# A change to a kernel

A Trainium2 kernel in raw Bass. Each change is traced through the code before it is run; then its result is given, and at the end why.

## The inputs

From the reference program:

~~~python
kernel_name = 'mk_decoder_postln_d1_seqx_r4_6bf86f'
~~~

The reference program's inputs, by name, type and shape:

~~~text
x: float32 [16, 100, 512]
ctx_512: float32 [16, 361, 128]
L0_attn_Wq: float32 [512, 512]
L0_attn_bq: float32 [512]
L0_attn_Wk: float32 [128, 512]
L0_attn_bk: float32 [128]
L0_attn_Wv: float32 [128, 512]
L0_attn_bv: float32 [128]
L0_attn_Wo: float32 [512, 512]
L0_attn_bo: float32 [512]
L0_xattn_Wq: float32 [512, 512]
L0_xattn_Wkv_expand: float32 [1024, 128]
L0_xattn_Wout: float32 [512, 512]
L0_ffn_gate_w: float32 [8, 512]
L0_ffn_expert_w: float32 [8, 512, 512]
L0_ffn_expert_b: float32 [8, 512]
~~~

## The kernel

This version passes the check below. Parts that the changes do not touch are left out, as marked.

~~~python
from contextlib import ExitStack
import concourse.bass as bass
from concourse import mybir
F32 = mybir.dt.float32
F32R = mybir.dt.float32r
U32 = mybir.dt.uint32
ALU = mybir.AluOpType
ACT = mybir.ActivationFunctionType
AX_X = mybir.AxisListType.X
B, T, D, P = 16, 100, 512, 128
KC = D // P
HQ, HKV, HD = 32, 8, 16
J = HQ // HKV
XH, XD = 16, 32
XC = 4
KVW = HKV * HD
QKW = D + KVW
QKVW = D + 2 * KVW
E = 8
EPS = 1e-5
# ... lines 21 to 27 stand in the diff
LO = 32
def build_decoder(nc, x, xT, ctxT, w_qkv, b_qkv, w_o, b_o, w_xkv, w_xq, w_xo, w_gate, w_exp, b_exp,
                  rope_cos, rope_sin, ident_c, select_c, causal_c, causal_t_c, expert_ids_c, out):
    with ExitStack() as ctx:
        def sb(name, shape, dt=F32, stack=ctx):
# ... lines 33 to 37 left out
        const_ready = sem("const_ready")
# ... lines 39 to 53 left out
        roped_cos = sem("roped_cos")
# ... lines 55 to 93 left out
        xqt_high = sem("xqt_high")
        xqt_split = sem("xqt_split")
# ... lines 96 to 102 left out
        stx_done = sem("stx_done")
        expx_done = sem("expx_done")
        pvx_done = sem("pvx_done")
        xrecip_done = sem("xrecip_done")
# ... lines 107 to 154 left out
        banks = ctx.enter_context(nc.psum_tensor("banks", [P, 8, 512], F32))
        PJ = [banks[:, 0, :], banks[:, 1, :]]
        PT = [banks[:, 2, :], banks[:, 3, :]]
        PU = [banks[:, 4, :], banks[:, 5, :]]
        PO = [banks[:, 6, :], banks[:, 7, :]]
        TB = [banks[:, i, :] for i in (2, 3, 0, 1)]
# ... lines 161 to 180 left out
        ident_r = sb("ident_r", [P, P], F32R)
        minus_half = sb("minus_half", [T, 1])
        eps_col = sb("eps_col", [T, 1])
        def three_passes(out, a_hi, a_lo, b_hi, b_lo, first=True, last=True):
            nc.tensor.matmul(out, a_hi, b_hi, start=first, stop=False)
            nc.tensor.matmul(out, a_hi, b_lo, start=False, stop=False)
            return nc.tensor.matmul(out, a_lo, b_hi, start=False, stop=last)
        with ExitStack() as attn:
            def asb(name, shape, dt=F32):
                return sb(name, shape, dt, attn)
            weights = [("qkv", w_qkv, KC, QKVW), ("o", w_o, KC, D), ("xkv", w_xkv, 1, 2 * D),
                       ("xq", w_xq, KC, D), ("xo", w_xo, KC, D)]
# ... lines 193 to 195 left out
            landing, at = {}, 0
            for n, _, kc, m in weights:
                if at + kc * m > B * D:
                    at = 0
                landing[n] = w_landing[:, at:at + kc * m].rearrange("p (c m) -> p c m", c=kc)
# ... lines 201 to 212 stand in the diff
            xT_hi = asb("xT_hi", [P, KC, T], F32R)
            xT_lo = asb("xT_lo", [P, KC, T], F32R)
            qk = asb("qk", [T, QKW])
            rot_c = asb("rot_c", [T, QKW])
            rot_s = asb("rot_s", [T, QKW])
            q_parts = asb("q_parts", [T, HQ, 2, HD], F32R)
            k_parts = asb("k_parts", [T, 2, HKV, 2, HD], F32R)
            qT = asb("qT", [P, 2, J, T], F32R)
            kT = asb("kT", [P, 2, 2, 4, T], F32R)
            v_wide = asb("v_wide", [T, 2, 4, VPITCH])
# ... lines 223 to 229 stand in the diff
            norms = asb("norms", [T, 2, 10])
            (stats, moments, var_eps, rstd), (ystats, ymoments, yvar_eps, yrstd) = (
                (norms[:, n, 0:6], norms[:, n, 6:8], norms[:, n, 8:9], norms[:, n, 9:10]) for n in range(2))
            x1 = asb("x1", [T, D])
# ... lines 234 to 237 left out
            x1T_hi = asb("x1T_hi", [P, KC, T], F32R)
            x1T_lo = asb("x1T_lo", [P, KC, T], F32R)
            xq_tok = asb("xq_tok", [T, D])
            xk_oT = asb("xk_oT", [P, D])
# ... lines 242 to 253 stand in the diff
            summed_y = rot_c[:, 0:D]
            oxT_hi = asb("oxT_hi", [P, KC, T], F32R)
            oxT_lo = asb("oxT_lo", [P, KC, T], F32R)
            def chunked(src):
# ... lines 258 to 266 left out
            with nc.Block() as block:
                @block.sync
                def _(sp):
# ... lines 270 to 284 left out
                    for dst, src in ((ident, ident_c), (bias_qkv, b_qkv), (cos_t, rope_cos), (sin_t, rope_sin),
                                     (bias_o, b_o), (select_in, select_c), (causal_in, causal_c), (causal_t_in, causal_t_c)):
# ... lines 287 to 292 left out
                    load_weight("xo", w_xo)
                    def step(it, self_, cross, outp, more):
# ... lines 295 to 300 left out
                def _(act):
                    def copy(dst, src):
                        return nc.scalar.activation(dst, src, ACT.Copy)
                    def split_weight(n):
                        act.wait_ge(w_loaded[n], 16)
                        copy(w_hi[n][:], landing[n]).then_inc(w_high, 1)
                    def split_x(b):
                        act.wait_ge(xT_loaded, 16 * b + 16)
                        act.wait_ge(kv_done, b)
                        copy(xT_hi[:], xT_in[:]).then_inc(x_high, 1)
                    def copy_kT(b):
                        act.wait_ge(kt_done, b + 1)
                        for strip in range(4):
                            rows = slice(32 * strip, 32 * strip + 32)
                            copy(kT[rows, :, :, strip, :], PO[0][rows, 0:4 * T].rearrange("p (s h t) -> p s h t", s=2, h=2))\
                                .then_inc(kt_read, 1)
                    def high_qk(b):
                        act.wait_ge(roped, b + 1)
                        copy(q_parts[:, :, 0, :], qk[:, 0:D].rearrange("t (h d) -> t h d", d=HD))\
                            .then_inc(q_high, 1)
                        for dup in range(2):
                            copy(k_parts[:, 0, :, dup, :], qk[:, D:QKW].rearrange("t (h d) -> t h d", d=HD))\
                                .then_inc(k_high, 1)
                    split_x(0)
                    split_weight("qkv")
                    act.wait_ge(const_loaded, 16 * 8)
                    copy(ident_r[:], ident[:]).then_inc(const_ready, 1)
                    copy(select[:], select_in[:]).then_inc(const_ready, 1)
# ... lines 329 to 335 stand in the diff
                        if self_:
                            for n in range(2):
                                act.wait_ge(qt_done, 2 * b + n + 1)
                                copy(qT[:, n], PJ[n][:, 0:4 * T]).then_inc(qt_read, 1)
                        if cross:
                            act.wait_ge(x1t_done, c + 1)
                            copy(x1T_hi[:], PO[1][:, 0:KC * T]).then_inc(x1t_high, 1)
                            act.wait_ge(xk_done, c + 1)
                            copy(xk_tok[:], PU[1][0:T, :]).then_inc(xk_copied, 1)
                            act.wait_ge(xv_done, c + 1)
                            copy(xv_wide[:, :, 0:XD], PJ[1][0:T, :].rearrange("t (h d) -> t h d", d=XD))\
                                .then_inc(xv_copied, 1)
                        if self_:
                            act.wait_ge(ctx_loaded, 16 * b + 16)
                            copy(cT_hi[:], cT_in[:]).then_inc(c_high, 1)
                        if more:
                            split_x(b + 1)
                        if cross:
                            act.wait_ge(xq_done, c + 1)
                            copy(xq_tok[:], PJ[0][0:T, :]).then_inc(xq_copied, 1)
                        if outp:
                            act.wait_ge(cross_norm, 4 * y + 4)
# ... lines 358 to 364 stand in the diff
                            act.wait_ge(mt_done, b + 1)
                            copy(maxT[:], PO[1][:, 0:J * T]).then_inc(mt_read, 1)
                        for u in range(HKV):
                            if self_:
# ... lines 369 to 371 left out
                                elif outp:
                                    act.wait_ge(pvx_done, 4 * it - 7 + u)
                                nc.scalar.activation(probs[:, u % 4], PU[u % 2][0:T, 0:J * T], ACT.Exp,
                                                     scale=SELF_SCALE).then_inc(exp_done, 1)
                            if u == 4 and cross:
                                if outp:
                                    act.wait_ge(yres_added, c)
                                copy(x1_old[:], x1[:]).then_inc(x1_kept, 1)
                        if cross:
                            act.wait_ge(mxt_done, c + 1)
                            copy(xmaxT[:], PJ[1][:, 0:XC * T]).then_inc(mxt_read, 1)
# ... lines 383 to 387 left out
                        for i in range(XC):
# ... lines 389 to 392 left out
                            if i == 1 and self_:
                                act.wait_ge(self_norm, 2 * b + 2)
                                copy(oT_hi[:], oT[:]).then_inc(ot_high, 1)
                            if cross:
                                act.wait_ge(stx_done, 4 * c + i + 1)
                                if self_:
                                    act.wait_ge(pv_done, 8 * b + 4 + i + 1)
                                else:
                                    act.wait_ge(pvx_done, 4 * c + i - 3)
                                nc.scalar.activation(probs[:, i], PU[i % 2][0:T, 0:XC * T], ACT.Exp,
                                                     scale=CROSS_SCALE).then_inc(expx_done, 1)
                    pipeline(act, step)
                @block.gpsimd
                def _(pool):
                    def split_x(b):
                        pool.wait_ge(x_high, b + 1)
# ... lines 409 to 415 stand in the diff
                    nc.gpsimd.memset(xv_wide[:], 1.0).then_inc(const_ready, 1)
                    nc.gpsimd.memset(kT[:].bitcast(F32), 0.0).then_inc(const_ready, 1)
                    nc.gpsimd.memset(minus_half[:], -0.5).then_inc(const_ready, 1)
                    nc.gpsimd.memset(eps_col[:], EPS).then_inc(const_ready, 1)
                    def rotate(b, cross_before, outp_before):
                        pool.wait_ge(k_ready, b + 1)
                        if cross_before:
# ... lines 423 to 429 stand in the diff
                                                    qk[:, D:QKW].rearrange("t (h d) -> t h d", d=HD),
                                                    k_parts[:, 0, :, dup, :].bitcast(F32), ALU.subtract)\
# ... lines 432 to 438 stand in the diff
                        if self_:
                            pool.wait_ge(xin_loaded, 16 * b + 16)
                            pool.wait_ge(res_added, b)
                            nc.gpsimd.tensor_tensor(xres[:], xin[:], bias_o[:], ALU.add).then_inc(xres_ready, 1)
# ... lines 443 to 468 left out
                def _(dve):
                    v = nc.vector
                    def low_part(dst, src, hi):
                        return v.tensor_tensor(dst, src, hi.bitcast(F32), ALU.subtract)
                    def split_weight(n):
# ... lines 474 to 480 stand in the diff
                        v.tensor_tensor(qk[:, 0:D], PJ[0][0:T, :], bias_qkv[:, 0:D], ALU.add)\
                            .then_inc(q_ready, 1)
                        dve.wait_ge(kv_done, b + 1)
                        v.tensor_tensor(qk[:, D:QKW], PJ[1][0:T, 0:KVW], bias_qkv[:, D:QKW], ALU.add)\
                            .then_inc(k_ready, 1)
                        v.tensor_tensor(v_wide[:, :, :, 0:HD],
                                        PJ[1][0:T, KVW:2 * KVW].rearrange("t (a h d) -> t a h d", a=2, d=HD),
                                        bias_qkv[:, QKW:QKVW].rearrange("t (a h d) -> t a h d", a=2, d=HD),
                                        ALU.add).then_inc(kv_ready, 1)
                        dve.wait_ge(q_ready, b + 1)
# ... lines 491 to 500 stand in the diff
                        v.tensor_tensor(qk[:], rot_c[:], rot_s[:], ALU.add).then_inc(roped, 1)
                    def low_q(b):
                        dve.wait_ge(q_high, b + 1)
                        low_part(q_parts[:, :, 1, :], qk[:, 0:D].rearrange("t (h d) -> t h d", d=HD),
                                 q_parts[:, :, 0, :]).then_inc(q_split, 1)
                    def cross_reciprocals(half, first, last):
                        cols = slice(first * T, last * T)
                        v.reciprocal(xrecip[:, cols], PT[half][:, cols]).then_inc(xrecip_done, 1)
                    def cross_normalise(i):
                        at = 64 * (i % 2)
                        v.tensor_tensor(oxT[XD * i:XD * i + XD, :], PT[i // 2][at:at + XD, 0:XC * T],
                                        xrecip[at + XD:at + 2 * XD, :], ALU.mult).then_inc(cross_norm, 1)
                    rotate(0, False)
                    low_q(0)
                    def step(it, self_, cross, outp, more):
                        b, c, y = it, it - 1, it - 2
                        if outp:
                            dve.wait_ge(pvx_done, 4 * y + 4)
                            dve.wait_ge(cross_norm, 4 * y + 2)
                            cross_reciprocals(1, 0, 2)
                        for g in range(HKV):
                            if g == 0 and cross:
                                dve.wait_ge(x1t_high, c + 1)
                                low_part(x1T_lo[:], PO[1][:, 0:KC * T].rearrange("p (c t) -> p c t", c=KC), x1T_hi[:])\
                                    .then_inc(x1t_split, 1)
                            if self_:
                                dve.wait_ge(s_done, 8 * b + g + 1)
                                col = 32 * (g % 4) + g // 4
                                v.reduce_max(row_max[:, :, col], PU[g % 2][0:T, 0:J * T].rearrange("q (j k) -> q j k", j=J),
                                             AX_X).then_inc(s_max, 1)
                            if g < 2 and outp:
                                cross_reciprocals(1, g + 2, g + 3)
                            if g == 2 and outp:
                                dve.wait_ge(xrecip_done, XRECIPS * y + XRECIPS)
                                cross_normalise(2)
# ... lines 536 to 544 stand in the diff
                        if outp:
                            dve.wait_ge(wxo_done, y + 1)
                            dve.wait_ge(x1_kept, y + 1)
# ... lines 548 to 561 stand in the diff
                                v.tensor_scalar(x2[:, y, :], summed_y[:], ymoments[:, 0:1], yrstd[:], ALU.subtract, ALU.mult)\
                                    .then_inc(x2_ready, 1)
                        if self_:
                            for half in range(2):
                                dve.wait_ge(pv_done, 8 * b + 4 * half + 4)
# ... lines 567 to 571 left out
                                v.tensor_tensor(oT[64 * half:64 * half + 64, :], PO[half][0:P // 2, 0:J * T], recip[:],
                                                ALU.mult).then_inc(self_norm, 1)
# ... lines 574 to 578 left out
                        if self_:
                            dve.wait_ge(ot_high, b + 1)
                            low_part(oT_lo[:], oT[:].rearrange("p (c t) -> p c t", c=KC), oT_hi[:]).then_inc(ot_split, 1)
                        if more:
                            rotate(b + 1, cross)
                        if cross:
# ... lines 585 to 595 stand in the diff
                            if more:
                                dve.wait_ge(roped, b + 2)
# ... lines 598 to 608 stand in the diff
                                dve.wait_ge(x1_kept, b)
                            v.tensor_scalar(x1[:], summed[:], moments[:, 0:1], rstd[:], ALU.subtract, ALU.mult)\
                                .then_inc(x1_ready, 1)
# ... lines 612 to 618 stand in the diff
                @block.tensor
                def _(pe):
                    mm = nc.tensor.matmul
                    def transposed(bank, tok):
                        for k in range(KC):
                            last = nc.tensor.transpose(bank[:, k * T:(k + 1) * T], tok[:, k * P:(k + 1) * P], ident[0:T, 0:T])
                        return last
                    def project_chunk(out, a_hi, a_lo, n, k, cols=slice(0, D)):
                        return three_passes(out, a_hi[:, k, :], a_lo[:, k, :], w_hi[n][:, k, cols], w_lo[n][:, k, cols],
                                            k == 0, k == KC - 1)
                    def project_qkv(k):
                        last_q = project_chunk(PJ[0][0:T, :], xT_hi, xT_lo, "qkv", k)
                        last_kv = project_chunk(PJ[1][0:T, 0:2 * KVW], xT_hi, xT_lo, "qkv", k, slice(D, QKVW))
                        if k == KC - 1:
                            last_q.then_inc(q_done, 1)
                            last_kv.then_inc(kv_done, 1)
                    def transpose_k(b):
                        pe.wait_ge(k_split, 2 * b + 2)
                        parts = k_parts[:].rearrange("t s h u d -> t (s h u d)")
                        for m in range(4):
# ... lines 639 to 645 stand in the diff
                    for k in range(KC):
                        project_qkv(k)
                    transpose_k(0)
                    def step(it, self_, cross, outp, more):
                        b, c, y = it, it - 1, it - 2
                        if self_:
# ... lines 652 to 654 left out
                            for n in range(2):
                                for m in range(4):
                                    last = mm(PJ[n][:, m * T:(m + 1) * T], parts[:, (4 * n + m) * P:(4 * n + m + 1) * P],
                                              ident_r[0:T, 0:T], start=True, stop=True)
                                last.then_inc(qt_done, 1)
                        if cross:
# ... lines 661 to 665 left out
                            three_passes(PU[1][0:T, :], cT_hi[:], cT_lo[:], w_hi["xkv"][:, 0, 0:D], w_lo["xkv"][:, 0, 0:D])\
                                .then_inc(xk_done, 1)
                        for g in range(HKV):
                            if g == 1 and cross:
                                if self_:
                                    pe.wait_ge(qt_read, 2 * b + 2)
                                three_passes(PJ[1][0:T, :], cT_hi[:], cT_lo[:], w_hi["xkv"][:, 0, D:2 * D],
# ... lines 673 to 675 left out
                            if self_:
# ... lines 677 to 680 left out
                                if g == 1 and cross:
# ... lines 682 to 684 left out
                                for j in range(J):
                                    last = mm(PU[g % 2][0:T, j * T:(j + 1) * T], qT[:, gh, j, :], kT[:, 0, gh, g % 4, :],
                                              start=True, stop=True)
                                last.then_inc(s_done, 1)
                            if cross and 1 <= g <= KC:
                                if g == 1:
                                    pe.wait_ge(x1t_split, c + 1)
                                last = project_chunk(PJ[0][0:T, :], x1T_hi, x1T_lo, "xq", g - 1)
                                if g == KC:
                                    last.then_inc(xq_done, 1)
                        if cross:
                            pe.wait_ge(xv_copied, c + 1)
                            pe.wait_ge(xq_copied, c + 1)
                            transposed(PJ[1], xq_tok).then_inc(xqt_done, 1)
                            transposed(PO[0], xk_tok).then_inc(xkt_done, 1)
                        if self_:
                            pe.wait_ge(s_max, 8 * b + 8)
                            for j in range(J):
                                last = mm(PO[1][:, j * T:(j + 1) * T], row_max[:, j, :], ident_r[0:T, 0:T], start=True, stop=True)
                            last.then_inc(mt_done, 1)
                        if outp:
                            if isinstance(it, int) and it == 2:
                                pe.wait_ge(w_ready, w_order["xo"] + 1)
                            pe.wait_ge(oxt_split, y + 1)
                            for k in range(KC):
# ... lines 710 to 721 stand in the diff
                            gh, bank = g // 4, PU[g % 2][0:T, 0:J * T]
                            mm(bank, select[:, g:g + 1].to_broadcast([P, T]), maxT[:], start=True, stop=False)
                            mm(bank, kT[:, 0, gh, g % 4, :], qT[:, gh], start=False, stop=False)
                            mm(bank, kT[:, 1, gh, g % 4, :], qT[:, gh], start=False, stop=True)\
                                .then_inc(st_done, 1)
                        def values(g):
                            pe.wait_ge(exp_done, 8 * b + g + 1)
                            stationary = v_wide[:, g // 4].rearrange("k h n -> k (h n)")[:, (g % 4) * P:(g % 4 + 1) * P]
                            mm(PO[g // 4][:, 0:J * T], stationary, probs[:, g % 4].rearrange("k j q -> k (j q)"),
                               start=(g % 4 == 0), stop=(g % 4 == 3)).then_inc(pv_done, 1)
                        if self_:
# ... lines 733 to 739 stand in the diff
                                scores_t(g)
                            if cross and g <= XC:
                                cross_scores(g - 1)
                            if self_:
# ... lines 744 to 750 stand in the diff
                            values(HKV - 1)
                        if more:
# ... lines 753 to 771 stand in the diff
                        if more:
                            for k in range(KC):
                                project_qkv(k)
                        if cross:
                            if outp:
                                pe.wait_ge(yres_added, y + 1)
                            cross_values(0)
                            cross_scores_t(1)
# ... lines 780 to 785 left out
                        if cross:
                            cross_values(1)
                            cross_scores_t(2)
                        if self_:
                            for k in range(KC // 2, KC):
                                last = project_chunk(PO[1][0:T, :], oT_hi, oT_lo, "o", k)
                            last.then_inc(wo_done, 1)
                        if more:
                            transpose_k(b + 1)
                        if cross:
                            cross_scores_t(3)
                            cross_values(2)
                            cross_values(3)
# ... lines 799 to 826 left out
        with nc.Block() as block:
# ... lines 828 to 846 left out
            def _(act):
                def copy(dst, src):
                    return nc.scalar.activation(dst, src, ACT.Copy)
                def high_expert(e):
                    act.wait_ge(ew_loaded[e], 16)
                    copy(ew_hi[e][:], ew_in[e][:]).then_inc(ew_high, 1)
                def logits_copy(g):
                    act.wait_ge(gate_done, g + 1)
                    copy(logits[:, g * GB:(g + 1) * GB], PT[0][0:T, 0:GB * E].rearrange("t (b e) -> t b e", b=GB))\
# ... lines 856 to 858 left out
                def gates_copy(g):
                    act.wait_ge(gt_done, g + 1)
                    copy(gT_hi[:, g], PT[1][0:E, 0:GT]).then_inc(gt_high, 1)
                for b in range(0, B, 2):
                    act.wait_ge(t2_done, b + 1)
                    copy(x2T[:, b // GB, b % GB], TB[b % 4][:, 0:KC * T]).then_inc(t2_even, 1)
# ... lines 865 to 869 left out
                def group(tg):
                    for e in range(E):
                        act.wait_ge(scaled, tg * E + e + 1)
                        copy(xg_hi[e % 2][:], xg_in[e % 2][:]).then_inc(xg_high, 1)
                        if isinstance(tg, int):
# ... lines 875 to 880 left out
                            if e == 4:
                                act.wait_ge(eb_loaded, 16)
                                copy(eb_hi[0:E], eb_in).then_inc(eb_high, 1)
                                copy(eb_hi[LO:LO + E], eb_in).then_inc(eb_high, 1)
# ... lines 885 to 910 left out
            def _(dve):
                v = nc.vector
                def route(g):
                    at = slice(g * GB, (g + 1) * GB)
# ... lines 915 to 925 left out
                    for r in range(2):
                        v.tensor_tensor(pick[:, r, at], ids[:].unsqueeze(1).to_broadcast([T, GB, E]),
                                        top_atf[:, at, r].unsqueeze(2).to_broadcast([T, GB, E]), ALU.is_equal)\
# ... lines 929 to 934 left out
                    v.tensor_tensor(share[:, 1, at], ex[:, at], share[:, 0, at], ALU.mult).then_inc(top_step, 1)
                    dve.wait_ge(top_step, 8 * g + 6)
                    for r in range(2):
                        v.tensor_tensor(pick[:, r, at], pick[:, r, at], share[:, r, at].unsqueeze(2).to_broadcast([T, GB, E]),
                                        ALU.mult).then_inc(top_step, 1)
                    dve.wait_ge(top_step, 8 * g + 8)
                    v.tensor_tensor(gates[:, at], pick[:, 0, at], pick[:, 1, at], ALU.add).then_inc(gates_ready, 1)
                def low_gates(g):
                    dve.wait_ge(gt_high, g + 1)
                    v.tensor_tensor(gT_lo[:, g], PT[1][0:E, 0:GT], gT_hi[:, g].bitcast(F32), ALU.subtract)\
# ... lines 945 to 951 left out
                def scale(tg, e, fill=False):
# ... lines 953 to 956 left out
                    v.tensor_tensor(xg_in[s][:], x2T[:, tg].rearrange("p b c t -> p c b t"),
                                    PJ[s][:, 0:GT].rearrange("p (b t) -> p b t", b=GB).unsqueeze(1)
                                    .to_broadcast([P, KC, GB, T]), ALU.mult).then_inc(scaled, 1)
# ... lines 960 to 968 left out
                        v.tensor_tensor(sumT[:, oc].rearrange("p (b t) -> p b t", b=GB),
                                        PY[oc][:, 0:GT].rearrange("p (b t) -> p b t", b=GB), x2T[:, tg, :, oc, :], ALU.add)\
                            .then_inc(summed_t, 1)
                def normalise(tg, pair):
# ... lines 973 to 979 stand in the diff
                        dve.wait_ge(fin_rstd, tg * GB + i + 1)
                        dve.wait_ge(fin_free[i], 16 * (tg + 1))
                        v.tensor_scalar(fin[:, i, :], PT[i % 2][0:T, :], fmoments[:, i, 0:1], frstd[:, i:i + 1],
                                        ALU.subtract, ALU.mult).then_inc(fin_ready, 1)
# ... lines 984 to 1004 left out
            def _(pe):
                mm = nc.tensor.matmul
                def gate_logits(g):
                    for b in range(g * GB, (g + 1) * GB):
                        for k in range(KC):
                            last = mm(PT[0][0:T, (b % GB) * E:(b % GB) * E + E], x2T[:, g, b % GB, k, :], gate_in[:, k, :],
                                      start=k == 0, stop=k == KC - 1)
                    last.then_inc(gate_done, 1)
                def transpose_gates(g):
                    pe.wait_ge(gates_ready, g + 1)
                    for i in range(GB):
                        last = nc.tensor.transpose(PT[1][0:E, i * T:(i + 1) * T], gates[:, g * GB + i, :], ident[0:T, 0:T])
                    last.then_inc(gt_done, 1)
                for b in range(B):
# ... lines 1019 to 1023 left out
                    for k in range(KC):
                        last = nc.tensor.transpose(TB[b % 4][:, k * T:(k + 1) * T], x2[:, b, k * P:(k + 1) * P], ident[0:T, 0:T])
                    last.then_inc(t2_done, 1)
# ... lines 1027 to 1032 left out
                def spread_gates(tg, e, fill=False):
                    if not fill:
                        pe.wait_ge(scaled, tg * E + e - 1)
                    mm(PJ[e % 2][:, 0:GT], spread[:, e:e + 1].to_broadcast([P, P]), gT[:, tg], start=True, stop=True)\
                        .then_inc(gb_done, 1)
                def expert(tg, e):
# ... lines 1039 to 1042 left out
                    for oc in range(KC):
                        cols, acc = slice(oc * P, (oc + 1) * P), PY[oc][:, 0:GT]
                        if e == 0 and not first:
                            pe.wait_ge(summed_t, (tg - 1) * KC + oc + 1)
                        if e == E - 1:
                            if first and oc == 0:
                                pe.wait_ge(eb_split, 2)
                            mm(acc, eb_hi[:, cols], gT[:, tg], start=False, stop=False)
                            mm(acc, eb_lo[:, cols], gT[:, tg], start=False, stop=False)
                        for k in range(KC):
                            last = three_passes(acc, ew_hi[e][:, k, cols], ew_lo[e][:, k, cols], xg_hi[e % 2][:, k], xg_lo[e % 2][:, k],
                                                e == 0 and k == 0, e == E - 1 and k == KC - 1)
                        if oc == KC - 1:
                            last.then_inc(xg_used, 1)
                        elif e == E - 1:
                            last.then_inc(y_done, 1)
                def back(tg, pair):
                    for i in (2 * pair, 2 * pair + 1):
# ... lines 1061 to 1064 left out
                        for k in range(KC):
                            last = nc.tensor.transpose(PT[i % 2][0:T, k * P:(k + 1) * P], sumT[:, k, i * T:(i + 1) * T], ident[:])
                        last.then_inc(yt_done, 1)
# ... lines 1068 to 1101 left out
def kernel(x, ctx_512, L0_attn_Wq, L0_attn_bq, L0_attn_Wk, L0_attn_bk, L0_attn_Wv, L0_attn_bv, L0_attn_Wo, L0_attn_bo,
           L0_xattn_Wq, L0_xattn_Wkv_expand, L0_xattn_Wout, L0_ffn_gate_w, L0_ffn_expert_w, L0_ffn_expert_b):
    import numpy as np
    import concourse.bacc as bacc
    from concourse.bass_utils import run_bass_kernel_spmd
    def q_order(w):
        return w.reshape(2, 4, J, HD, -1).transpose(0, 2, 1, 3, 4).reshape(D, -1)
    def x_order(w):
        return w.reshape(4, XC, XD, -1).transpose(1, 0, 2, 3).reshape(D, -1)
    def rows(v):
        return np.broadcast_to(np.asarray(v)[None, :], (T, v.shape[0]))
    x, ctx = np.asarray(x), np.asarray(ctx_512)
    wq, bq = q_order(np.asarray(L0_attn_Wq)), q_order(np.asarray(L0_attn_bq)[:, None])[:, 0]
    wkv = np.asarray(L0_xattn_Wkv_expand)
# ... lines 1116 to 1124 stand in the diff
        "xT": x.reshape(B * T, D).T,
        "ctxT": ctx[:, :T, :].reshape(B * T, P).T,
        "w_qkv": np.concatenate([wq, np.asarray(L0_attn_Wk), np.asarray(L0_attn_Wv)]).T,
        "b_qkv": rows(np.concatenate([bq, np.asarray(L0_attn_bk), np.asarray(L0_attn_bv)])),
        "w_o": np.asarray(L0_attn_Wo).T.reshape(HKV, J, HD, D).transpose(1, 0, 2, 3).reshape(D, D),
        "b_o": rows(L0_attn_bo),
        "w_xkv": np.concatenate([x_order(wkv[:D]), wkv[D:]]).T,
        "w_xq": x_order(np.asarray(L0_xattn_Wq)).T,
        "w_xo": x_order(np.asarray(L0_xattn_Wout).T),
# ... lines 1134 to 1145 stand in the diff
    nc = bacc.Bacc("TRN2", target_bir_lowering=False, num_devices=1)
    args = [nc.dram_tensor(k, v.shape, mybir.dt.from_np(v.dtype), kind="ExternalInput").ap() for k, v in arrays.items()]
    args.append(nc.dram_tensor("out", (B, T, D), F32, kind="ExternalOutput").ap())
    build_decoder(nc, *args)
    r = run_bass_kernel_spmd(nc, [arrays], core_ids=[0])
    return r.results[0]["out"]
~~~

## The check

Each version is built for the chip and then run in the instruction-level simulator with its race detector on. The run must end, and the outputs must be finite and agree with the reference within bounds. A version can fail by a data race, a semaphore race, a deadlock, NaN or inf, wrong values, a read of memory that it has not written, or a refusal by the build. The simulator fills memory that was never written with NaN and refuses most reads of bytes that still belong to an earlier tile.

## Change 1, to the kernel above

~~~diff
--- before.py
+++ after.py
@@ -21,7 +21,7 @@
 SELF_SCALE = HD ** -0.5
 CROSS_SCALE = XD ** -0.5
 VPITCH = P + HD
-XRECIPS = 6
+XRECIPS = 5
 GB = 4
 NG = B // GB
 GT = GB * T
@@ -201,12 +201,12 @@
                 at += kc * m
             bias_qkv = asb("bias_qkv", [T, QKVW])
             bias_o = asb("bias_o", [T, D])
-            cos_t = asb("cos_t", [T, QKW])
-            sin_t = asb("sin_t", [T, QKW])
-            causal = asb("causal", [T, XC, T], F32R)
-            causal_t = asb("causal_t", [T, XC, T], F32R)
-            select_in = asb("select_in", [P, HKV])
-            select = asb("select", [P, HKV], F32R)
+            cos_t = asb("cos_t", [T, HD])
+            sin_t = asb("sin_t", [T, HD])
+            causal = asb("causal", [T, T], F32R)
+            causal_t = asb("causal_t", [T, T], F32R)
+            select_in = asb("select_in", [P, HKV + XC])
+            select = asb("select", [P, HKV + XC], F32R)
             xin = asb("xin", [T, D])
             xres = asb("xres", [T, D])
             xT_in = asb("xT_in", [P, KC, T])
@@ -223,7 +223,7 @@
             row_max = asb("row_max", [T, J, P], F32R)
             maxT = asb("maxT", [P, J * T], F32R)
             probs = asb("probs", [T, 4, J, T])
-            causal_in, causal_t_in = probs[:, 0], probs[:, 1]
+            causal_in, causal_t_in = probs[:, 0, 0], probs[:, 1, 0]
             summed = rot_s[:, 0:D]
             oT_hi = asb("oT_hi", [P, KC, T], F32R)
             oT_lo = asb("oT_lo", [P, KC, T], F32R)
@@ -242,12 +242,11 @@
             xk_tok = xk_oT[0:T, :]
             oT = xk_oT[:, 0:J * T]
             xv_wide = asb("xv_wide", [T, XH, 2 * XD])
-            xqT_hi = asb("xqT_hi", [P, XC, T], F32R)
-            xqT_lo = asb("xqT_lo", [P, XC, T], F32R)
+            xqT_hi = asb("xqT_hi", [P, XC, 4, T], F32R)
+            xqT_lo = asb("xqT_lo", [P, XC, 4, T], F32R)
             xkT_hi = asb("xkT_hi", [P, XC, T], F32R)
             xkT_lo = asb("xkT_lo", [P, XC, T], F32R)
-            xrow_max = asb("xrow_max", [T, XC, P], F32R)
-            xmaxT = asb("xmaxT", [P, XC * T], F32R)
+            xrow_max, xmaxT = row_max, maxT
             xrecip = asb("xrecip", [P, XC * T])
             recip = xrecip[0:P // 2, :]
             oxT = asb("oxT", [P, XC * T])
@@ -329,7 +328,7 @@
                     copy(causal[:], causal_in).then_inc(const_ready, 1)
                     copy(causal_t[:], causal_t_in).then_inc(const_ready, 1)
                     high_qk(0)
-                    act.wait_ge(const_ready, 11)
+                    act.wait_ge(const_ready, 12)
                     copy_kT(0)
                     def step(it, self_, cross, outp, more):
                         b, c, y = it, it - 1, it - 2
@@ -358,7 +357,10 @@
                             copy(oxT_hi[:], oxT[:]).then_inc(oxt_high, 1)
                         if cross:
                             act.wait_ge(xqt_done, c + 1)
-                            copy(xqT_hi[:], PJ[1][:, 0:XC * T]).then_inc(xqt_high, 1)
+                            for strip in range(4):
+                                rows = slice(32 * strip, 32 * strip + 32)
+                                copy(xqT_hi[rows, :, strip, :], PJ[1][rows, 0:XC * T].rearrange("p (c t) -> p c t", c=XC))\
+                                    .then_inc(xqt_high, 1)
                             act.wait_ge(xkt_done, c + 1)
                             copy(xkT_hi[:], PO[0][:, 0:XC * T]).then_inc(xkt_high, 1)
                         if self_:
@@ -409,7 +411,8 @@
                         nc.gpsimd.tensor_tensor(xT_lo[:], xT_in[:], xT_hi[:].bitcast(F32), ALU.subtract)\
                             .then_inc(x_split, 1)
                     nc.gpsimd.memset(row_max[:].bitcast(F32), 0.0).then_inc(const_ready, 1)
-                    nc.gpsimd.memset(xrow_max[:].bitcast(F32), 0.0).then_inc(const_ready, 1)
+                    nc.gpsimd.memset(xqT_hi[:].bitcast(F32), 0.0).then_inc(const_ready, 1)
+                    nc.gpsimd.memset(xqT_lo[:].bitcast(F32), 0.0).then_inc(const_ready, 1)
                     nc.gpsimd.memset(v_wide[:], 0.0).then_inc(zeroed, 1)
                     pool.wait_ge(zeroed, 1)
                     nc.gpsimd.memset(v_wide[:, :, :, P // 2:P // 2 + HD], 1.0).then_inc(const_ready, 1)
@@ -423,7 +426,9 @@
                             pool.wait_ge(roped, b)
                         if outp_before:
                             pool.wait_ge(x2_ready, b - 2)
-                        nc.gpsimd.tensor_tensor(rot_c[:], qk[:], cos_t[:], ALU.mult).then_inc(roped_cos, 1)
+                        nc.gpsimd.tensor_tensor(rot_c[:].rearrange("t (h d) -> t h d", d=HD), qk[:].rearrange("t (h d) -> t h d", d=HD),
+                                                cos_t[:].unsqueeze(1).to_broadcast([T, HQ + HKV, HD]), ALU.mult)\
+                            .then_inc(roped_cos, 1)
                         for dup in range(2):
                             pool.wait_ge(k_high, 2 * b + dup + 1)
                             nc.gpsimd.tensor_tensor(k_parts[:, 1, :, dup, :],
@@ -432,7 +437,7 @@
                                 .then_inc(k_split, 1)
                     split_x(0)
                     pool.wait_ge(const_loaded, 16 * 8)
-                    pool.wait_ge(const_ready, 11)
+                    pool.wait_ge(const_ready, 12)
                     rotate(0, False, False)
                     def step(it, self_, cross, outp, more):
                         b, c, y = it, it - 1, it - 2
@@ -474,7 +479,7 @@
                         dve.wait_ge(w_high, w_order[n] + 1)
                         low_part(w_lo[n][:], landing[n], w_hi[n][:]).then_inc(w_ready, 1)
                     split_weight("qkv")
-                    dve.wait_ge(const_ready, 11)
+                    dve.wait_ge(const_ready, 12)
                     dve.wait_ge(const_loaded, 16 * 8)
                     def rotate(b, x1_before):
                         dve.wait_ge(q_done, b + 1)
@@ -491,10 +496,10 @@
                         dve.wait_ge(k_ready, b + 1)
                         if x1_before:
                             dve.wait_ge(x1_ready, b - 1)
-                        halves = [t.rearrange("t (h s d) -> t h s d", s=2, d=HD // 2)
-                                  for t in (rot_s[:], qk[:], sin_t[:])]
+                        halves = [t.rearrange("t (h s d) -> t h s d", s=2, d=HD // 2) for t in (rot_s[:], qk[:])]
                         for s in range(2):
-                            v.tensor_tensor(halves[0][:, :, s], halves[1][:, :, 1 - s], halves[2][:, :, s],
+                            sines = sin_t[:, s * HD // 2:(s + 1) * HD // 2].unsqueeze(1).to_broadcast([T, HQ + HKV, HD // 2])
+                            v.tensor_tensor(halves[0][:, :, s], halves[1][:, :, 1 - s], sines,
                                             ALU.mult).then_inc(roped_sin, 1)
                         dve.wait_ge(roped_sin, 2 * b + 2)
                         dve.wait_ge(roped_cos, b + 1)
@@ -536,9 +541,11 @@
                             if g == 3 and outp:
                                 cross_normalise(3)
                         if cross:
-                            dve.wait_ge(xqt_high, c + 1)
-                            low_part(xqT_lo[:], PJ[1][:, 0:XC * T].rearrange("p (c t) -> p c t", c=XC), xqT_hi[:])\
-                                .then_inc(xqt_split, 1)
+                            for strip in range(4):
+                                rows = slice(32 * strip, 32 * strip + 32)
+                                dve.wait_ge(xqt_high, 4 * c + strip + 1)
+                                low_part(xqT_lo[rows, :, strip, :], PJ[1][rows, 0:XC * T].rearrange("p (c t) -> p c t", c=XC),
+                                         xqT_hi[rows, :, strip, :]).then_inc(xqt_split, 1)
                             dve.wait_ge(xkt_high, c + 1)
                             low_part(xkT_lo[:], PO[0][:, 0:XC * T].rearrange("p (c t) -> p c t", c=XC), xkT_hi[:])\
                                 .then_inc(xkt_split, 1)
@@ -548,14 +555,14 @@
                             v.tensor_tensor(summed_y[:], PT[0][0:T, :], x1_old[:], ALU.add).then_inc(yres_added, 1)
                             dve.wait_ge(yres_added, y + 1)
                             v.bn_stats(ystats[:], summed_y[:]).then_inc(ystats_done, 1)
-                            dve.wait_ge(const_ready, 11)
+                            dve.wait_ge(const_ready, 12)
                             dve.wait_ge(ystats_done, y + 1)
                             v.bn_aggr(ymoments[:], ystats[:]).then_inc(ymom_done, 1)
                         for i in range(XC):
                             if cross:
                                 dve.wait_ge(sx_done, 4 * c + i + 1)
                                 bank = (PJ[0], PT[1])[i % 2]
-                                v.reduce_max(xrow_max[:, :, 32 * i], bank[0:T, 0:XC * T].rearrange("q (c k) -> q c k", c=XC),
+                                v.reduce_max(xrow_max[:, i].rearrange("q (h r) -> q h r", h=XC)[:, :, 2], bank[0:T, 0:XC * T].rearrange("q (c k) -> q c k", c=XC),
                                              AX_X).then_inc(sx_max, 1)
                             if i == 1 and outp:
                                 dve.wait_ge(yrstd_done, y + 1)
@@ -585,11 +592,9 @@
                             dve.wait_ge(pvx_done, 4 * c + 2)
                             if self_:
                                 dve.wait_ge(self_norm, 2 * b + 2)
-                            cross_reciprocals(0, 0, 1)
+                            cross_reciprocals(0, 0, 2)
                         if more:
                             low_q(b + 1)
-                        if cross:
-                            cross_reciprocals(0, 1, 3)
                         if self_:
                             dve.wait_ge(wo_done, b + 1)
                             dve.wait_ge(xres_ready, b + 1)
@@ -598,11 +603,9 @@
                             v.tensor_tensor(summed[:], PO[1][0:T, :], xres[:], ALU.add).then_inc(res_added, 1)
                             dve.wait_ge(res_added, b + 1)
                             v.bn_stats(stats[:], summed[:]).then_inc(stats_done, 1)
-                            dve.wait_ge(const_ready, 11)
+                            dve.wait_ge(const_ready, 12)
                             dve.wait_ge(stats_done, b + 1)
                             v.bn_aggr(moments[:], stats[:]).then_inc(mom_done, 1)
-                        if cross:
-                            cross_reciprocals(0, 3, 4)
                         if self_:
                             dve.wait_ge(rstd_done, b + 1)
                             if cross:
@@ -612,7 +615,9 @@
                         if cross:
                             if outp:
                                 dve.wait_ge(oxt_split, c)
-                            dve.wait_ge(xrecip_done, XRECIPS * c + 3)
+                            dve.wait_ge(pvx_done, 4 * c + 4)
+                            cross_reciprocals(0, 2, 4)
+                            dve.wait_ge(xrecip_done, XRECIPS * c + 2)
                             cross_normalise(0)
                             cross_normalise(1)
                     pipeline(dve, step)
@@ -639,7 +644,7 @@
                             last = mm(PO[0][:, m * T:(m + 1) * T], parts[:, m * P:(m + 1) * P], ident_r[0:T, 0:T],
                                       start=True, stop=True)
                         last.then_inc(kt_done, 1)
-                    pe.wait_ge(const_ready, 11)
+                    pe.wait_ge(const_ready, 12)
                     pe.wait_ge(const_loaded, 16 * 8)
                     pe.wait_ge(w_ready, w_order["qkv"] + 1)
                     pe.wait_ge(x_split, 1)
@@ -710,12 +715,13 @@
                                 last = project_chunk(PT[0][0:T, :], oxT_hi, oxT_lo, "xo", k)
                             last.then_inc(wxo_done, 1)
                         def cross_scores(i):
-                            rows, bank = slice(32 * i, 32 * i + 32), (PJ[0], PT[1])[i % 2]
+                            bank = (PJ[0], PT[1])[i % 2]
                             if i >= 2:
                                 pe.wait_ge(sx_max, 4 * c + i - 1)
-                            mm(bank[0:T, 0:XC * T], ident_r[0:T, 0:T], causal[:], start=True, stop=False)
+                            mm(bank[0:T, 0:XC * T].rearrange("q (h k) -> q h k", h=XC), ident_r[0:T, 0:T],
+                               causal[:].unsqueeze(1).to_broadcast([T, XC, T]), start=True, stop=False)
                             for h in range(XC):
-                                last = mm(bank[0:T, h * T:(h + 1) * T], xqT_hi[rows, h, :], xkT_hi[rows, h, :],
+                                last = mm(bank[0:T, h * T:(h + 1) * T], xqT_hi[:, h, i, :], xkT_hi[:, h, :],
                                           start=False, stop=h == XC - 1)
                             last.then_inc(sx_done, 1)
                         def scores_t(g):
@@ -733,7 +739,7 @@
                             pe.wait_ge(mt_read, b + 1)
                             scores_t(0)
                         if cross:
-                            pe.wait_ge(xqt_split, c + 1)
+                            pe.wait_ge(xqt_split, 4 * c + 4)
                             pe.wait_ge(xkt_split, c + 1)
                         for g in range(1, HKV):
                             if self_:
@@ -744,7 +750,7 @@
                                 values(g - 1)
                         if cross:
                             pe.wait_ge(sx_max, 4 * c + 4)
-                            for h in range(XC):
+                            for h in range(4):
                                 last = mm(PJ[1][:, h * T:(h + 1) * T], xrow_max[:, h, :], ident_r[0:T, 0:T], start=True, stop=True)
                             last.then_inc(mxt_done, 1)
                         if self_:
@@ -753,19 +759,18 @@
                             pe.wait_ge(x_split, b + 2)
                         if cross:
                             pe.wait_ge(mxt_read, c + 1)
-                        def cross_scores_t(i):
-                            rows, bank = slice(32 * i, 32 * i + 32), PU[i % 2][0:T]
-                            mm(bank[:, 0:XC * T], ident_r[0:T, 0:T], causal_t[:], start=True, stop=False)
-                            mm(bank[:, 0:XC * T], select[:, i:i + 1].to_broadcast([P, T]), xmaxT[:], start=False, stop=False)
-                            for h in range(XC):
-                                last = three_passes(bank[:, h * T:(h + 1) * T], xkT_hi[rows, h, :], xkT_lo[rows, h, :],
-                                                    xqT_hi[rows, h, :], xqT_lo[rows, h, :], False, h == XC - 1)
-                            last.then_inc(stx_done, 1)
-                        def cross_values(i):
-                            pe.wait_ge(expx_done, 4 * c + i + 1)
-                            for h in range(XC):
-                                last = mm(PT[i // 2][64 * (i % 2):64 * (i % 2) + 64, h * T:(h + 1) * T],
-                                          xv_wide[:, XC * i + h, :], probs[:, i, h, :], start=True, stop=True)
+                        def cross_scores_t(n):
+                            bank = PU[n % 2][0:T, 0:XC * T].rearrange("k (s q) -> k s q", s=4)
+                            mm(bank, ident_r[0:T, 0:T], causal_t[:].unsqueeze(1).to_broadcast([T, XC, T]), start=True, stop=False)
+                            bank = PU[n % 2][0:T, 0:XC * T]
+                            mm(bank, select[:, HKV + n:HKV + n + 1].to_broadcast([P, T]), xmaxT[:], start=False, stop=False)
+                            three_passes(bank, xkT_hi[:, n, :], xkT_lo[:, n, :], xqT_hi[:, n], xqT_lo[:, n], False, True)\
+                                .then_inc(stx_done, 1)
+                        def cross_values(n):
+                            pe.wait_ge(expx_done, 4 * c + n + 1)
+                            for i in range(4):
+                                last = mm(PT[i // 2][64 * (i % 2):64 * (i % 2) + 64, n * T:(n + 1) * T],
+                                          xv_wide[:, XC * i + n, :], probs[:, n, i, :], start=True, stop=True)
                             last.then_inc(pvx_done, 1)
                         if cross:
                             cross_scores_t(0)
@@ -973,7 +978,7 @@
                     for i in (2 * pair, 2 * pair + 1):
                         dve.wait_ge(yt_done, tg * GB + i + 1)
                         v.bn_stats(fstats[:, i, :], PT[i % 2][0:T, :]).then_inc(fin_stats, 1)
-                        dve.wait_ge(const_ready, 11)
+                        dve.wait_ge(const_ready, 12)
                         dve.wait_ge(fin_stats, tg * GB + i + 1)
                         v.bn_aggr(fmoments[:, i, :], fstats[:, i, :]).then_inc(fin_mom, 1)
                     for i in (2 * pair, 2 * pair + 1):
@@ -1116,9 +1121,11 @@
     inv_freq = (1.0 / 10000.0 ** (np.arange(0, HD, 2, dtype=np.float32) / HD)).astype(np.float32)
     ang = np.arange(T, dtype=np.float32)[:, None] * inv_freq[None, :]
     cos, sin = np.cos(ang), np.sin(ang)
-    select = np.zeros((P, HKV), np.float32)
+    select = np.zeros((P, HKV + XC), np.float32)
     for g in range(HKV):
         select[32 * (g % 4) + g // 4, g] = -1.0
+    for n in range(XC):
+        select[32 * n + 2, HKV + n] = -1.0
     causal = np.where(np.arange(T)[None, :] <= np.arange(T)[:, None], 0.0, -1e30).astype(np.float32)
     arrays = {
         "x": x,
@@ -1134,12 +1141,12 @@
         "w_gate": np.asarray(L0_ffn_gate_w).T,
         "w_exp": np.asarray(L0_ffn_expert_w),
         "b_exp": np.asarray(L0_ffn_expert_b),
-        "rope_cos": np.tile(np.concatenate([cos, cos], 1), (1, QKW // HD)),
-        "rope_sin": np.tile(np.concatenate([-sin, sin], 1), (1, QKW // HD)),
+        "rope_cos": np.concatenate([cos, cos], 1),
+        "rope_sin": np.concatenate([-sin, sin], 1),
         "ident": np.eye(P, dtype=np.float32),
         "select": select,
-        "causal": np.broadcast_to(causal[:, None, :], (T, XC, T)),
-        "causal_t": np.broadcast_to(causal.T[:, None, :], (T, XC, T)),
+        "causal": causal,
+        "causal_t": causal.T,
         "expert_ids": np.broadcast_to(np.arange(E, dtype=np.float32)[None, :], (T, E)),
     }
     arrays = {f"in_{k}": np.ascontiguousarray(v) for k, v in arrays.items()}
~~~

### Trace

1. Hunks in order.
   - `XRECIPS` 6 to 5.
   - `cos_t`/`sin_t` shrink to [T,16], `causal`/`causal_t` to [T,T], and `select` grows to 12 columns.
   - The `causal_in` views become `probs[:, 0, 0]` and `probs[:, 1, 0]`.
   - `xqT_hi/lo` become [P,4,4,T]; `xrow_max, xmaxT` become aliases of `row_max, maxT`.
   - `const_ready` waits go from 11 to 12, with one more Pool memset.
   - ACT and DVE copy `PJ[1]` by strips, so `xqt_high` and `xqt_split` count 4 per trip.
   - Both rotations broadcast their tables.
   - The cross maxima go to column `32h+2`.
   - The reciprocals of `PT[0]` become columns 0:2, then 2:4 at the end.
   - `cross_scores`, `cross_scores_t` and `cross_values` are rewritten; the last now spreads chunk n over both PT banks.
   - The host arrays follow.

2. Space per partition: cos/sin lose 2*624*4 = 4992 bytes, causal 2*300*4 = 2400, xrow_max 2048 and xmaxT 1600. Select adds 32 and xqT adds 2*1200*4 = 9600. The net is 1408 bytes less, so space closes.

3. `const_ready`: ACT gives ident_r, select, causal and causal_t = 4. Pool gives row_max, xqT_hi, xqT_lo, the v_wide ones, xv_wide, kT, minus_half and eps_col = 8. The total is 12. The zeroed strips of xqT are written once by Pool. ACT passes `act.wait_ge(const_ready, 12)` before any step and DVE waits 12 as well, so the memsets precede the strip writes.

4. Tables. `s * HD // 2` gives 0 and 8, with ends 8 and 16. The slice [T,8] broadcasts to [T,40,8], matching `halves[1][:, :, 1 - s]` of 640/16 = 40 heads. The host rows are [-sin, sin], one head period. The cosine has shape [T,40,16]. The `probs` landing slots are disjoint [T,T] areas, and ACT reads them before its own first exp. Closed.

5. Does the shared `row_max` mix values? The self columns are `32 * (g % 4) + g // 4`: 0, 32, 64, 96, 1, 33, 65, 97. The cross columns are 2, 34, 66, 98. The self transposes read all 128 columns, col 2 included; the cross maxima wait `sx_done`, incremented by a later PE matmul. The Trainium skill (TensorE) states that matmuls complete in program order, so the read ends before that write. The next self write waits `s_done` of the next trip, later on PE than the `mxt_done` matmuls. Stale columns are finite and meet a zero in `select`. Closed.

6. Shared `maxT`. For trip b, ACT writes it after `mt_done` b+1. Its last reader is `cross_scores_t(3)` of the previous trip, earlier on PE. The cross copy waits `mxt_done` c+1, which PE issues after `scores_t(7)`. PE reads the cross copy only after `mxt_read` c+1, and the self copy after `mt_read` b+1. Closed.

7. Head arithmetic. `x_order` puts head 4a+c in chunk c, strip a. `cross_scores(i)` reads `xqT_hi[:, h, i, :]`, nonzero in strip i only, against all of `xkT_hi[:, h, :]`: head 4i+h. The maximum goes to `row_max[:, i, 32h+2]`; its transpose is row 32h+2, block i. `select[32 * n + 2, HKV + n] = -1.0` picks row 32n+2, giving minus the maximum of head 4i+n in block i. `three_passes` with `xqT_hi[:, n]` gives the same head in block i. `cross_values(n)` pairs `xv_wide[:, XC * i + n]` with `probs[:, n, i, :]` and writes strip half i, column block n, as before. The values agree.

8. Strip copies: ACT reads quadrant s+1 of `PJ[1]` while DVE may read quadrant s, gated by `4 * c + strip + 1`. PSUM permits two engines in different quadrants of one bank. DVE strip s waits for ACT strip s to finish, so they never share a quadrant. PE waits `4 * c + 4`. Closed.

9. Counters: per c, the reciprocals are (0,0,2), (0,2,4), then (1,0,2), (1,2,3), (1,3,4) = 5. `cross_normalise(0)` waits 5c+2, and `cross_normalise(2)` waits 5y+5. For c=0 these are 2 and 5; for c=7, 37 and 40; for c=15, 77 and 80. `cross_norm` still counts 4. The added `pvx_done` 4c+4 wait needs `cross_values(3)`, whose exp needs `stx_done`. The printed chain has no return to a later DVE instruction, so no cycle shows.

10. PT ownership. Before, `cross_values(0)` and `(1)` filled `PT[0]`, and `(2)` and `(3)` filled `PT[1]`. So `dve.wait_ge(pvx_done, 4 * c + 2)` meant `PT[0]` was complete and PE had moved to the other bank. Now every `cross_values(n)` writes `PT[0]` (i=0,1) and `PT[1]` (i=2,3). Entry is safe: `sx_max` 4c+4 frees `PT[1]`, and `yres_added` y+1 frees `PT[0]`.

11. What separates `cross_reciprocals(0, 0, 2)` from `cross_values(2)`? DVE reads `PT[0][:, 0:200]` over all 128 partitions after pvx 4c+2. PE then runs `cross_scores_t(2)`, the o projection, `transpose_k`, `cross_scores_t(3)` and `cross_values(2)`, which writes `PT[0]` columns 200:300 on partitions 0:128 with `start=True`. The bytes are disjoint, but bank 2 and all four quadrants are the same.

12. Does any wait close it? `cross_values(2)` waits `expx_done` 4c+3. That exp waits `stx_done` 4c+3 and `pv_done` 8b+7, or in the last trip `pvx_done` 4c-1. None follows the DVE read. `transpose_k(b+1)` depends through `k_split` on `roped`, which DVE issues in `rotate` before the reciprocal. The printed tail `cross_scores_t(3)`, `cross_values(2)`, `cross_values(3)` holds no wait on `xrecip_done`. In trip it=1 (c=0), DVE starts at pvx 2 and PE may enter values(2) with no word from DVE. In it=8 (c=7), the numbers are 30 and expx 31. In it=16 (c=15) no self work stands between, and PE has only two score groups before the write. The o projection has left-out lines; its waits cannot all be seen.

13. The Trainium skill (PSUM) says that a TensorE write and a VectorE read in one bank and quadrant collide even at disjoint columns, and that guarding goes by bank × quadrant, not address. The second read, `cross_reciprocals(0, 2, 4)`, waits 4c+4 and is safe, as are `cross_normalise(0)` and `(1)`. Only the early half is exposed. On many schedules PE's score matmuls give DVE enough time, so actual overlap is possible rather than certain; the missing order holds on every trip with a cross stage.

14. Weighing: layout, counters, space and aliases close. The one fault found is the early reciprocal of `PT[0]` with PE still to write that bank, unordered in the printed lines. It is a PSUM bank conflict. The reservation is that the columns are disjoint and the time gap may be wide. The forecast is a data race.

Verdict before the run: it fails with a data race (chance of passing: 40 in 100).

### Result

The version failed with a data race.

~~~text
PsumBankConflict: PSUM bank conflict (core 0): PE WRITE(banks) and the earlier DVE READ(banks) both use PSUM bank 2, partitions 0-31, and nothing orders them: the earlier instruction is DVE instruction #66 and engine PE is only synchronized with DVE instructions through #65.
Prior Instruction I-890 : DVE Reciprocal wait:S[self_norm]>=4 out=[dt.float32@xrecip_set:[[400, 128], [1, 200]]] in=[dt.float32@banks_set+1024:[[4096, 128], [1, 200]]]  update:S[xrecip_done]++1
Current Instruction I-1754 :  PE Matmult wait:S[expx_done]>=3 out=[dt.float32@banks_set+1224:[[4096, 64], [1, 100]]] in=[dt.float32@probs_set+800:[[1600, 100], [1, 100]], dt.float32@xv_wide_set+128:[[1024, 100], [1, 64]]] start_tensor_calc=True stop_tensor_calc=True tile_size=(128, 64) tile_position=(0, 0) 
~~~

## Trying a fix

Steps 11 and 12 found it: `self_norm` 4 and `expx_done` 3 put DVE #66 and the matmul at it=1, c=0. Offsets 1024 and 1224 are columns 0 and 200 of bank 2. PE needs the reciprocal's own completion before `cross_values(2)`, which keeps the early read.

~~~diff
--- before.py
+++ after.py
@@ -800,4 +800,5 @@
                         if cross:
                             cross_scores_t(3)
+                            pe.wait_ge(xrecip_done, XRECIPS * c + 1)
                             cross_values(2)
                             cross_values(3)
~~~

Each earlier chunk adds five, so 5c+1 is exactly the early reciprocal. Increment 5c+2 waits for `pvx_done` 4c+4, behind this PE wait, so the count cannot race. The reciprocal needs only `cross_values(1)` and self work already issued on PE, so no cycle shows. `cross_values(3)` follows on PE and is covered. The left-out waits and a second hidden fault remain the risk; passing is likely. Chance of passing: 88 in 100.

The patched version passed the check.

The run confirms the cure in the simulator; the patched version was not run on a chip. The wait supplies the missing order for the whole bank and keeps the early read and the new layout. It gives up PE starting `cross_values(2)` before DVE's early reciprocal ends. "The reciprocal needs only `cross_values(1)` and self work already issued on PE" is false: `rotate(b + 1, cross)` before it also waits for Pool's `roped_cos`.

## Why change 1 failed

The order must cover bank and quadrant, not bytes; the Trainium skill (PSUM) states this rule. Before the change, among the cross values `cross_values(0)` and `(1)` alone filled `PT[0]`, so `pvx_done` 4c+2 meant that PE had finished with that bank for the trip.

A run on the chip could go wrong when the accesses overlap in time: the hardware then raises an error and the read can return wrong data, disjoint columns included.

The trace in hindsight. The forecast was right. Steps 10 to 13 decided it, with the correct pair, bank and trip. Step 12 could not see every wait around the o projection; the message settles that for it=1. The same gap at it=8 and it=16 was not shown by a message. Step 13 closed the second read by `pvx_done` 4c+4, which the patched version still relies on. The net saving of 1408 bytes, the 12 increments of `const_ready` and the 2 and 5 of `xrecip_done` all recount. No second fault showed in the patched version.

To carry over. When a change moves matmul outputs between PSUM banks, recheck for each early reader whether its semaphore count still means that PE has finished with the bank in the quadrants read, not merely with the columns read; if it does not, PE's next write there must wait for the reader, as in the patch, or the reader must wait for PE's later count, as `cross_reciprocals(0, 2, 4)` does with `pvx_done` 4c+4.
